# A change to a kernel

A Trainium2 kernel in raw Bass. Each change is traced through the code before it is run; then its result is given, and at the end why.

## The inputs

The reference program's inputs, by name, type and shape:

~~~text
x: float32 [64, 32, 512]
cond_128: float32 [64, 128]
fside_S_0: float32 [32]
L0_cond_W0: float32 [128, 128]
L0_cond_b0: float32 [128]
L0_cond_W1: float32 [128, 128]
L0_cond_b1: float32 [128]
L0_cond_W2: float32 [128, 8]
L0_cond_b2: float32 [8]
L0_cond_weight: float32 [8, 32, 32, 1]
L0_cond_bias_k: float32 [8, 32]
L0_attn_in_proj_w: float32 [10304, 512]
L0_attn_conv_weight: float32 [6144, 4]
L0_attn_conv_bias: float32 [6144]
L0_attn_dt_bias: float32 [64]
L0_attn_A_log: float32 [64]
L0_attn_D: float32 [64]
L0_attn_norm_weight: float32 [4096]
L0_attn_out_proj_w: float32 [512, 4096]
L0_cond2_weight: float32 [32, 8, 9]
L0_cond2_c_weight: float32 [32, 128]
L0_ffn_weight: float32 [512, 512]
L0_ffn_bias: float32 [512]
L0_ffn_centroids: float32 [64, 512]
L0_ffn_assignments: int32 [512]
~~~

## The kernel

This version passes the check below. Parts that the changes do not touch are left out, as marked.

~~~python
from contextlib import ExitStack
import concourse.bass as bass
from concourse import mybir
from concourse.alu_op_type import AluOpType as ALU
F32 = mybir.dt.float32
FR = mybir.dt.float32r
I32 = mybir.dt.int32
ACT = mybir.ActivationFunctionType
AX = mybir.AxisListType
NT = 16
NS = 32
XP = 520
RW = 3
RO = 2
C_ID, C_U, C_GM, C_WM, C_ONE, C_R, C_V, C_B4, C_T16, C_IOTA, C_END = 0, 128, 256, 384, 512, 640, 768, 800, 804, 820, 821
P_CW, P_CB, P_D, P_NW, P_B0, P_B1, P_DTB, P_AL, P_FS, P_END = 0, 192, 240, 272, 304, 305, 306, 307, 308, 309
ATANH = (0.3333333366025886, 0.19999853166420317, 0.14296178984803795, 0.10853288028800023, 0.11612164156967222)
GELU_IN = 128 + 128 + 64 + 8
class Queue:
    def __init__(self, book, step=1):
        self.items, self.book = [], book
    def wait(self, kind, key):
        self.items.append(("wait", kind, key))
    def op(self, fn, kind=None, key=None, step=1):
        if kind is not None:
            events = self.book.setdefault(kind, {})
            assert key not in events, (kind, key)
            events[key] = (len(events) + 1) * step
        self.items.append(("op", fn, kind, step))
    def emit(self, eng, sems):
        seen = {}
        for it in self.items:
            if it[0] == "wait":
                v = self.book[it[1]][it[2]]
                if seen.get(it[1], 0) < v:
                    eng.wait_ge(sems[it[1]], v)
                    seen[it[1]] = v
            else:
                ins = it[1](eng)
                if it[2] is not None:
                    ins.then_inc(sems[it[2]], it[3])
def adaln_attn_ffn_kernel(nc, x, emb, gin, b2, wbank, biask, w_in, w_dt, w_out, prm, cst, cw4, ctxw,
                          w_ffn, b_ffn, asg, x2s, out):
    ctx = ExitStack()
    with ctx:
        def sb(name, shape, dt=F32):
            return ctx.enter_context(nc.sbuf_tensor(name, shape, dt))
        acc = sb("acc", [128, NT, XP])
# ... lines 49 to 52 left out
        oh = sb("oh", [128, 4, 512], FR)
        ol = sb("ol", [128, 4, 512], FR)
        yh = sb("yh", [128, 2, 512], FR)
        yl = sb("yl", [128, 2, 512], FR)
# ... lines 57 to 89 left out
        C = sb("C", [128, C_END])
        P = sb("P", [128, P_END])
        AW = sb("AW", [128, NT, 32])
# ... lines 93 to 102 left out
        PS = ctx.enter_context(nc.psum_tensor("PS", [128, 8, 512], F32))
        PP, PT, PG, PY, PO = (0, 1, 4), 2, 3, (5, 6), (7, 7, 5, 6)
        SEG = (7, 6)
        book = {}
        pe, act, dve, pool, sp = (Queue(book) for _ in range(5))
# ... lines 108 to 111 left out
        def bc(a, *shape):
            return a.to_broadcast(list(shape))
# ... lines 114 to 121 left out
        for T in range(4):
# ... lines 123 to 132 left out
        def load_w(u, m):
            q = 10 * u + m
            if q >= RW:
                qq = q - RW
                sp.wait("w_lo", (qq // 10, qq % 10))
                sp.wait("w_hi", (qq // 10, qq % 10))
            sp.op(lambda e: e.dma_start(rw[:, q % RW, :], w_in[(10 * (u % 8) + m)]), f"ld_w{q % RW}", (u, m), 16)
        def load_o(u, j):
            q = 4 * u + j
            if q >= RO:
                qq = q - RO
                sp.wait("o_lo", (qq // 4, qq % 4))
                sp.wait("o_hi", (qq // 4, qq % 4))
            sp.op(lambda e: e.dma_start(ro[:, q % RO, :], w_out[4 * (u % 8) + j]), f"ld_o{q % RO}", (u, j), 16)
        def split_w_hi(u, m):
            q = 10 * u + m
            act.wait(f"ld_w{q % RW}", (u, m))
            if u >= 1:
                act.wait("proj", (2 * u - 1, m))
            act.op(lambda e: e.copy(wh[:, m, :], rw[:, q % RW, :]), "w_hi", (u, m))
        def split_w_lo(u, m):
            q = 10 * u + m
            pool.wait("w_hi", (u, m))
            pool.op(lambda e: e.tensor_tensor(wl[:, m, :], rw[:, q % RW, :], f(wh[:, m, :]), ALU.subtract), "w_lo", (u, m))
        def split_o_hi(u, j):
            q, c = 4 * u + j, P_NW + 4 * (u % 8) + j
            act.wait(f"ld_o{q % RO}", (u, j))
            if u >= 1:
                act.wait("O", (2 * u - 1, 3))
            act.op(lambda e: e.mul(oh[:, j, :], ro[:, q % RO, :], P[:, c:c + 1]), "o_hi", (u, j))
        def split_o_lo(u, j):
            q, c = 4 * u + j, P_NW + 4 * (u % 8) + j
            dve.wait("o_hi", (u, j))
            dve.op(lambda e: e.scalar_tensor_tensor(out=ol[:, j, :], in0=ro[:, q % RO, :], scalar=P[:, c:c + 1],
                                                    in1=f(oh[:, j, :]), op0=ALU.mult, op1=ALU.subtract), "o_lo", (u, j))
# ... lines 168 to 171 left out
        def keep_busy(times):
            pe.wait("ones", 0)
            for _ in range(times):
                pe.op(lambda e: e.matmul(PS[:, SEG[0], :], yh[:, 0, 0:128], yh[:, 0, :], start=True, stop=True))
# ... lines 176 to 201 left out
        dve.op(lambda e: e.tensor_tensor(lg, PS[0:64, PT, 0:8], b2t, ALU.add), "sx", 0)
        dve.wait("sx", 0)
        dve.op(lambda e: e.tensor_reduce(nm1, lg, AX.X, ALU.max, negate=True), "sx", 1)
        act.wait("sx", 1)
        act.op(lambda e: e.activation(eb, lg, ACT.Exp, bias=nm1, accum_out=sm1), "sxe", 0)
        dve.wait("sxe", 0)
        dve.op(lambda e: e.reciprocal(rc1, sm1), "sx", 2)
        dve.wait("sx", 2)
        dve.op(lambda e: e.tensor_scalar(att, eb, rc1, None, ALU.mult), "sx", 3)
        dve.wait("sx", 3)
        attx = cb[0:64, 1, 0:128].rearrange("p (t k) -> p t k", t=16)
        dve.op(lambda e: e.tensor_tensor(attx, bc(att.rearrange("p (o k) -> p o k", o=1), 64, 16, 8),
                                         bc(C[0:64, C_T16:C_T16 + 16].rearrange("p (t o) -> p t o", o=1), 64, 16, 8),
                                         ALU.mult), "sx", 4)
        keep_busy(6)
        pe.wait("sx", 4)
        pe.wait("ld_bk", 0)
        pe.op(lambda e: e.matmul(PS[:, PY[0], 0:128], C[0:64, C_R:C_R + 128], cb[0:64, 1, 0:128], start=True, stop=True), "mix", 0)
# ... lines 220 to 229 left out
        def mixing_weights_pool(c):
            pool.wait("mx", 0)
            pool.wait("ld_wb", 0)
            tmp = big[:, 1024 * c:1024 * c + 1024].rearrange("p (t o k) -> p t o k", t=4, o=32)
            pool.op(lambda e: e.tensor_tensor(
                tmp, bc(attr[:, 4 * c:4 * c + 4, :].rearrange("p t (o k) -> p t o k", o=1), 128, 4, 32, 8),
                bc(wb.rearrange("p (u o) k -> p u o k", u=1), 128, 4, 32, 8), ALU.mult), "mxp", (c, 8))
            for k in (4, 2, 1):
                dst = tmp[:, :, :, 0:k] if k > 1 else AW[:, 4 * c:4 * c + 4, :].rearrange("p t (o k) -> p t o k", k=1)
                pool.wait("mxp", (c, 2 * k))
                pool.op(lambda e, k=k, dst=dst: e.tensor_tensor(dst, tmp[:, :, :, 0:k], tmp[:, :, :, k:2 * k], ALU.add),
                        "mxp", (c, k))
        def mixing_weights_part(T, c):
            n = c - T
            attp = PS[:, PY[0], 0:128].rearrange("p (t k) -> p t k", t=16)
            tmp = big[:, 256 * T:256 * c].rearrange("p (t o k) -> p t o k", t=n, o=32)
            dve.op(lambda e: e.tensor_tensor(
                tmp, bc(attp[:, T:c, :].rearrange("p t (o k) -> p t o k", o=1), 128, n, 32, 8),
                bc(wb.rearrange("p (u o) k -> p u o k", u=1), 128, n, 32, 8), ALU.mult), "mxt", T)
            dve.wait("mxt", T)
            dve.op(lambda e: e.tensor_reduce(AW[:, T:c, :], tmp, AX.X, ALU.add), "awt", T)
        def bias_split():
            dve.wait("mix", 2)
            dve.op(lambda e: e.tensor_copy(agbh, PS[0:64, PG, 64:96]), "mx", 2)
            dve.wait("mx", 2)
            dve.op(lambda e: e.tensor_tensor(agbl, PS[0:64, PG, 64:96], f(agbh), ALU.subtract), "mx", 3)
# ... lines 256 to 271 left out
        def dt_weights():
            act.wait("ld_wd", 0)
            act.op(lambda e: e.copy(wdh[:, :], cb[:, 0, 0:256]), "wd", 0)
            dve.wait("wd", 0)
            dve.op(lambda e: e.tensor_tensor(wdl[:, :], cb[:, 0, 0:256], f(wdh[:, :]), ALU.subtract), "wdl", 0)
        def decay_rates():
            dve.wait("ld_p", 0)
            dve.op(lambda e: e.tensor_scalar(s4[:, 0:1], P[:, P_AL:P_AL + 1], 80.0, None, ALU.min), "al", 0)
            act.wait("al", 0)
            act.op(lambda e: e.activation(s4[:, 1:2], s4[:, 0:1], ACT.Exp), "rate", 0)
            dve.wait("rate", 0)
            dve.op(lambda e: e.tensor_scalar(scol[:, :], s4[:, 1:2], -1.0, None, ALU.mult), "al", 1)
        def X_bank(T):
            return (PT, PO[0], PY[1], PP[2], PY[0], PO[0], PY[1], PY[0])[T] if T < 8 else PT
# ... lines 286 to 315 left out
        def X_split(T, dst_h=None):
            a = 128 * (T % 8)
            src = PS[:, X_bank(T), :].rearrange("p (k t) -> p k t", k=4)
            act.wait("X", T)
            act.op(lambda e: e.copy(xh[:, :, a:a + 128], src), "xh", T)
            dve.wait("xh", T)
            dve.op(lambda e: e.tensor_tensor(xl[:, :, a:a + 128], src, f(xh[:, :, a:a + 128]), ALU.subtract), "xl", T)
        def D_bank(b):
            return PT if b == 0 else PY[0]
        def D_pe(b, free):
# ... lines 326 to 332 left out
            for k in range(4):
                for w, v in ((wdh, xh), (wdh, xl), (wdl, xh)):
                    fn = lambda e, k=k, w=w, v=v, n=n: e.matmul(PS[0:64, D_bank(b), :], w[:, 64 * k:64 * k + 64],
                                                                v[:, k, a:a + 512], start=(n == 0), stop=(n == 11))
                    pe.op(fn, "D", b) if n == 11 else pe.op(fn)
                    n += 1
        def D_chain(b):
            d, x = PS[:, D_bank(b), 0:256], PS[:, D_bank(b), 256:512]
            bias = P[0:64, P_DTB:P_DTB + 1]
            count = [0]
            def step(fn):
                if count[0]:
                    dve.wait("dch", (b, count[0] - 1))
                dve.op(fn, "dch", (b, count[0]))
                count[0] += 1
            def first():
# ... lines 349 to 360 left out
                dve.wait("de", b)
                step(lambda e: e.tensor_scalar(da[:, :], x, 2.0, None, ALU.add))
            def plus_max():
                dve.wait("dre", (b, 0))
                step(lambda e: e.scalar_tensor_tensor(out=dr[:, :], in0=dr[:, :], scalar=2.0, in1=d, op0=ALU.mult, op1=ALU.add))
            def last():
                dve.wait("al", 1)
                dve.wait("dch", (b, count[0] - 1))
                dve.op(lambda e: e.tensor_scalar(da[:, :], dr[:, :], scol[:, :], -120.0, ALU.mult, ALU.max), "dsp", b)
            fns = [lambda e: e.reciprocal(dr[:, :], da[:, :]),
                   lambda e: e.tensor_tensor(da[:, :], x, dr[:, :], ALU.mult),
                   lambda e: e.tensor_tensor(x, da[:, :], da[:, :], ALU.mult),
                   lambda e: e.tensor_scalar(dr[:, :], x, ATANH[4], None, ALU.mult)]
            fns += [lambda e, c=c: e.scalar_tensor_tensor(out=dr[:, :], in0=dr[:, :], scalar=c, in1=x, op0=ALU.add, op1=ALU.mult)
                    for c in ATANH[3:0:-1]]
            fns.append(lambda e: e.scalar_tensor_tensor(out=x, in0=dr[:, :], scalar=ATANH[0], in1=x, op0=ALU.add, op1=ALU.mult))
            fns.append(lambda e: e.scalar_tensor_tensor(out=dr[:, :], in0=x, scalar=1.0, in1=da[:, :], op0=ALU.add, op1=ALU.mult))
            return [first] + [lambda fn=fn: step(fn) for fn in fns] + [plus_max, last]
        def DT_pe(b, free):
            pe.wait("dsp", b)
            for w in free:
                pe.wait(*w)
            for i, src in enumerate((dr[:, 0:128], dr[:, 128:256], da[:, 0:128], da[:, 128:256])):
                fn = lambda e, i=i, src=src: e.transpose(PS[:, SEG[0], 128 * i:128 * i + 128], src, ident)
                pe.op(fn, "DT", b) if i == 3 else pe.op(fn)
        def DT_split(b):
            a = 4 * (b % 2)
            turned = lambda t: t[:, a:a + 4, :].rearrange("p (r i) c -> p i r c", r=2)
            dt, av_ = (PS[:, SEG[0], k:k + 256].rearrange("p (i r c) -> p i r c", i=2, r=2) for k in (0, 256))
            act.wait("DT", b)
            act.op(lambda e: e.copy(turned(dtt), dt), "dtt", b)
            act.op(lambda e: e.copy(turned(ah), av_), "ah", b)
            dve.wait("ah", b)
            dve.op(lambda e: e.tensor_tensor(turned(al), av_, f(turned(ah)), ALU.subtract), "alo", b)
        shared = [("mx", 3)]
        def who(n):
            return n // 16, (n % 16) // 2, n % 2
        def proj(n, m):
            half, g, tb = who(n)
# ... lines 400 to 403 left out
            if q >= 3:
# ... lines 405 to 407 left out
                else:
                    pe.wait("ev", (pn, pm_))
            elif q == 2:
                pe.wait("xl", 3)
            bank = PP[q % 3]
            i = 0
            for k in range(4):
                for w, v in ((wh, xh), (wh, xl), (wl, xh)):
                    fn = lambda e, k=k, w=w, v=v, i=i: e.matmul(PS[:, bank, :], w[:, m, 128 * k:128 * k + 128],
                                                                v[:, k, a:a + 512], start=(i == 0), stop=(i == 11))
                    pe.op(fn, "proj", (n, m)) if i == 11 else pe.op(fn)
                    i += 1
        def evac(n, m):
            half, g, tb = who(n)
            q = 10 * n + m
            bank = PP[q % 3]
            act.wait("proj", (n, m))
            if m < 6:
# ... lines 426 to 433 left out
                if z == 1 or z == 0:
                    act.wait("wdl", 0)
                act.op(lambda e: e.activation(cb[:, z % 2, :], PS[:, bank, :], ACT.Identity, bias=P[:, P_CB + c:P_CB + c + 1],
                                              scale=P[:, P_CW + 4 * c + 3:P_CW + 4 * c + 4]), "ev", (n, m))
            else:
                act.wait(*(("yg", (n - 1, 3)) if n >= 1 else ("mxp", (3, 1))))
                act.op(lambda e: e.activation(gate[:, m - 6, :], PS[:, bank, :], ACT.Silu), "ev", (n, m))
        def taps(n, m):
            half, g, tb = who(n)
            z, c = 6 * n + m, 6 * g + m
            cv = cb[:, z % 2, :].rearrange("p (s t) -> p s t", t=32)
            pv = PS[:, PP[(10 * n + m) % 3], :].rearrange("p (s t) -> p s t", t=32)
            dve.wait("ev", (n, m))
            for i, d in enumerate((1, 2, 3)):
                w = P[:, P_CW + 4 * c + 3 - d:P_CW + 4 * c + 4 - d]
                dve.op(lambda e, d=d, w=w: e.scalar_tensor_tensor(out=cv[:, :, d:32], in0=pv[:, :, 0:32 - d], scalar=w,
                                                                  in1=cv[:, :, d:32], op0=ALU.mult, op1=ALU.add),
                       "tap", (n, m, i))
                if i < 2:
# ... lines 453 to 468 left out
        def xsd_op(n, j):
            half, g, tb = who(n)
            act.wait("silu", (n, 2 + j))
            act.wait(*(("y", (n - 1, 3)) if n >= 1 else ("mxp", (3, 1))))
            c = P_D + 4 * g + j
            act.op(lambda e: e.mul(xsd[:, j, :], xs[:, j, :], P[:, c:c + 1]), "xsd", (n, j))
        def av(n):
            half, g, tb = who(n)
            b = 2 * half + tb
            pool.wait("dtt", b)
            pool.wait("ah", b)
            pool.wait("alo", b)
            if n >= 1:
                pool.wait("O", (n - 1, 3))
            for src, dst, kind in ((ah, avh, "avh"), (al, avl, "avl")):
                pool.op(lambda e, src=src, dst=dst: e.tensor_tensor(
                    dst.rearrange("p (i h t) -> p i h t", i=4, h=8),
                    bc(f(src[:, 4 * tb:4 * tb + 4, 8 * g:8 * g + 8]).rearrange("p i (h o) -> p i h o", o=1), 128, 4, 8, 32),
                    bc(C[:, C_V:C_V + 32].rearrange("p (a b t) -> p a b t", a=1, b=1), 128, 4, 8, 32), ALU.mult), kind, n)
        def seg(n):
            pe.wait("avh", n)
# ... lines 490 to 493 left out
            for r in range(2):
                if n >= 1:
                    pe.wait("acc", (n - 1, 1 + 2 * r))
                else:
                    pe.wait("xl", 5 + r)
                pe.op(lambda e, r=r: e.matmul(PS[:, SEG[r], :], uf[:, :], avh[:, 512 * r:512 * r + 512], start=True, stop=False))
                pe.op(lambda e, r=r: e.matmul(PS[:, SEG[r], :], uf[:, :], avl[:, 512 * r:512 * r + 512], start=False, stop=True),
                      "seg", (n, r))
        def expo(n):
            for r in range(2):
                act.wait("seg", (n, r))
                if n >= 1:
                    act.wait("M", (n - 1, 3))
                act.op(lambda e, r=r: e.activation(Lt[:, 512 * r:512 * r + 512], PS[:, SEG[r], :], ACT.Exp), "L", (n, r))
        def A(n, i):
# ... lines 509 to 517 left out
            for j in range(4):
                fn = lambda e, j=j: e.transpose(PS[:, PT, 128 * j:128 * j + 128], xs[:, j, a:a + 128], ident)
                pe.op(fn, "T", (n, i)) if j == 3 else pe.op(fn)
            pe.wait(*shared[0])
            shared[0] = ("Gm", (n, i))
            pe.op(lambda e: e.matmul(PS[:, PG, 128 * (i % 2):128 * (i % 2) + 128], Bs[:, a:a + 128], Cs[:, a:a + 128],
                                     start=True, stop=True), "G", (n, i))
        def A_dve(n, i):
            half, g, tb = who(n)
# ... lines 527 to 531 left out
            dve.op(lambda e: e.tensor_tensor(
                dtx[:, r, :].rearrange("p (h c) -> p h c", h=8), PS[:, PT, :].rearrange("p (h c) -> p h c", h=8),
                bc(dtt[:, 4 * tb + i, 8 * g:8 * g + 8].rearrange("p (h o) -> p h o", o=1), 128, 8, 64), ALU.mult), "dtx", (n, i))
            dve.wait("G", (n, i))
            if z >= 2:
                dve.wait("M", divmod(z - 2, 4))
            dve.op(lambda e: e.tensor_tensor(gmt[:, r, :], PS[:, PG, 128 * r:128 * r + 128], C[:, C_GM:C_GM + 128], ALU.mult),
                   "Gm", (n, i))
        def M_dve(n, i):
            r = i % 2
            if i >= 2 or n >= 1:
                dve.wait("Y", divmod(4 * n + i - 2, 4))
            dve.wait("L", (n, i // 2))
            dve.wait("Gm", (n, i))
            dve.op(lambda e: e.tensor_tensor(
                Mb[:, r], bc(Lt[:, 256 * i:256 * i + 256].rearrange("p (h o t) -> p h o t", h=8, o=1), 128, 8, 4, 32),
                bc(gmt[:, r, :].rearrange("p (o q t) -> p o q t", o=1, q=4), 128, 8, 4, 32), ALU.mult), "M", (n, i))
        def Y(n, i):
            z, r = 4 * n + i, i % 2
            pe.wait("M", (n, i))
            pe.wait("dtx", (n, i))
            if i >= 2:
                pe.wait("y", (n, i - 2))
            elif i == 1:
                pe.wait("L", (n, 1))
            elif n >= 1:
                pe.wait("acc", (n - 1, 2))
            if i == 0 and n in block_at:
                pe.wait("dsp", block_at[n])
            for h in range(8):
                c = 64 * (h % 2)
                fn = lambda e, h=h, c=c: e.matmul(PS[c:c + 64, PY[r], 128 * (h // 2):128 * (h // 2) + 128],
                                                  dtx[:, r, 64 * h:64 * h + 64], Mb[:, r, h], start=True, stop=True)
                pe.op(fn, "Y", (n, i)) if h == 7 else pe.op(fn)
        def y_dve(n, i):
            z, r, a = 4 * n + i, i % 2, 128 * i
# ... lines 568 to 577 left out
            dve.op(lambda e: e.tensor_tensor(y[:, r, :].rearrange("p (j t) -> p j t", j=4),
                                             PS[:, PY[r], :].rearrange("p (j t) -> p j t", j=4),
                                             xsd[:, :, a:a + 128], ALU.add), "y", (n, i))
            dve.wait("y", (n, i))
            for m in range(6, 10):
                dve.wait("ev", (n, m))
            if z >= 1:
                dve.wait("yl", divmod(z - 1, 4))
            dve.op(lambda e: e.tensor_tensor(yg[:, :].rearrange("p (j t) -> p j t", j=4),
                                             y[:, r, :].rearrange("p (j t) -> p j t", j=4),
                                             gate[:, :, a:a + 128], ALU.mult), "yg", (n, i))
        def y_act(n, i):
            z, r = 4 * n + i, i % 2
# ... lines 591 to 598 left out
            if z >= 2:
                act.wait("O", divmod(z - 2, 4))
            act.op(lambda e: e.copy(yh[:, r, :], yg[:, :]), "yh", (n, i))
        def y_pool(n, i):
            z, r = 4 * n + i, i % 2
            pool.wait("yq", (n, i))
            if z >= 1:
                pool.wait("ys2", divmod(z - 1, 4))
            pool.op(lambda e: e.tensor_tensor(ysum[:, :], yq[:, 0:256], yq[:, 256:512], ALU.add), "ys1", (n, i))
            pool.wait("ys1", (n, i))
            if z >= 2:
                pool.wait("S", divmod(z - 2, 4))
            pool.op(lambda e: e.tensor_tensor(yss[:, r, :], ysum[:, 0:128], ysum[:, 128:256], ALU.add), "ys2", (n, i))
            pool.wait("yh", (n, i))
            pool.op(lambda e: e.tensor_tensor(yl[:, r, :], yg[:, :], f(yh[:, r, :]), ALU.subtract), "yl", (n, i))
        def S(n, i):
            z, r = 4 * n + i, i % 2
            pe.wait("ys2", (n, i))
            pe.wait(*shared[0])
            shared[0] = ("var", (n, i))
            pe.op(lambda e: e.matmul(PS[:, PG, 256 + 128 * r:384 + 128 * r], yss[:, r, :], C[:, C_ONE:C_ONE + 128],
                                     start=True, stop=True), "S", (n, i))
        def rstd_dve(n, i):
            z, r = 4 * n + i, i % 2
            dve.wait("S", (n, i))
            if z >= 4:
                dve.wait("rs", divmod(z - 4, 4))
            dve.op(lambda e: e.tensor_scalar(vr[:, i:i + 1], PS[:, PG, 256 + 128 * r:257 + 128 * r], 1.0 / 512.0, 1e-5,
                                             ALU.mult, ALU.add), "var", (n, i))
        def rstd_pool(n, i):
            z = 4 * n + i
            pool.wait("var", (n, i))
            pool.wait("mh", 0)
            if z >= 4:
                pool.wait("acc", divmod(z - 4, 4))
            pool.op(lambda e: e.tensor_tensor(rs[:, i:i + 1], vr[:, i:i + 1], mh[:, 0:1], ALU.pow), "rs", (n, i))
        def O(n, i):
            z, r, u = 4 * n + i, i % 2, n // 2
            pe.wait("yh", (n, i))
            pe.wait("yl", (n, i))
            pe.wait("o_lo", (u, 3))
            if i == 0:
                pe.wait("L", (n, 0))
            elif i == 1:
                pe.wait("acc", (n, 0))
            else:
                pe.wait("y", (n, i))
            if i == 0 and n in block_at:
                pe.wait("ah", block_at[n])
                pe.wait("alo", block_at[n])
            q = 0
            for j in range(4):
                for v, w in ((yh, oh), (yh, ol), (yl, oh)):
                    fn = lambda e, j=j, v=v, w=w, q=q: e.matmul(PS[:, PO[i], :], v[:, r, 128 * j:128 * j + 128], w[:, j, :],
                                                                start=(q == 0), stop=(q == 11))
                    pe.op(fn, "O", (n, i)) if q == 11 else pe.op(fn)
                    q += 1
        def add_out(n, i):
            half, g, tb = who(n)
            T, r = 8 * half + 4 * tb + i, i % 2
            dve.wait("O", (n, i))
            dve.wait("rs", (n, i))
            dve.wait("X", T)
            if n >= 2 and g >= 1:
                dve.wait("acc", (n - 2, i))
            dve.op(lambda e: e.scalar_tensor_tensor(out=acc[:, T, 4:516], in0=PS[:, PO[i], :], scalar=rs[:, i:i + 1],
                                                    in1=acc[:, T, 4:516], op0=ALU.mult, op1=ALU.add), "acc", (n, i))
        dve.wait("ld_wb", 0)
        dve.wait("mx", 0)
# ... lines 668 to 672 left out
        for T in range(4):
            if T < 3:
                X_dve(T + 1)
            X_pe(T, [("mx", 1)] if T else [("sx", 0)])
            X_split(T)
            split_w_hi(0, T)
# ... lines 679 to 686 left out
        def X_tile(T, n):
            free = [{4: ("cxm", 0), 5: ("xl", 1), 6: ("xl", 2), 7: ("xl", 4)}.get(T, ("xl", T - 1))]
            if n >= 1:
                free.append(("dtx", (n - 1, 3)))
            X_pe(T, free)
            X_split(T)
        def stage(n):
# ... lines 694 to 696 left out
            for m in range(10 if real else 7):
                lag = 1
                if b is not None and 0 <= m - lag <= 3:
                    X_dve(4 * b + m - lag)
                if prev:
                    when = dict(O=(1, 3, 4, 5), rstd=(2, 4, 5, 6), acc=(2, 4, 5, 6)) if real else dict(O=(1, 2, 3, 4), rstd=(2, 3, 4, 5),
                                                                                                   acc=(2, 3, 4, 5))
                    at = lambda kind: [i for i in range(4) if when[kind][i] == m]
                    for i in at("rstd"):
                        rstd_dve(n - 1, i)
# ... lines 707 to 711 left out
                    if m <= 1:
                        A_dve(n - 1, m + 2)
                        M_dve(n - 1, m + 2)
                    for i in at("acc"):
                        add_out(n - 1, i)
                if real:
# ... lines 718 to 732 left out
                if real:
                    proj(n, m)
                    if n == 0 and m == 0:
                        D_pe(0, [("xl", 0)])
                    evac(n, m)
                    if n == 0 and m < 6:
                        split_w_hi(0, m + 4)
                        split_w_lo(0, m + 4)
# ... lines 741 to 747 left out
                    if m in (7, 8):
                        xsd_op(n, m - 5)
                    if n % 2 == 0 and 5 <= m <= 8:
                        split_o_hi(n // 2, m - 5)
                    if n % 2 == 0 and m >= 6:
                        split_o_lo(n // 2, m - 6)
                    if n % 2 == 1 and n < NS - 1:
                        split_w_hi(n // 2 + 1, m)
                        split_w_lo(n // 2 + 1, m)
                if n == 0 and m in (2, 3):
                    mixing_weights_pool(m)
                if n == 0 and m == 5:
                    DT_pe(0, [("xl", 5)])
                    DT_split(0)
                if b is not None:
                    if 1 <= m - lag <= 4:
                        X_tile(4 * b + m - 1 - lag, n)
                    if m == 6:
                        D_pe(b, [("acc", (n - 1, 2))] if n >= 1 else [("xl", 7)])
                        chain.extend(D_chain(b))
                if prev:
# ... lines 769 to 774 left out
                if real:
# ... lines 776 to 778 left out
                    if m >= 7:
                        A(n, m - 7)
                    if m == 9:
                        Y(n, 0)
                        Y(n, 1)
                        if b is not None:
                            DT_pe(b, [("L", (n, 0))])
                            DT_split(b)
                if prev and m == 0:
                    A(n - 1, 3)
                if n == NS:
                    if m == 4:
                        one_hot()
                    if m <= 3:
                        weights2(m)
                    if m >= 2:
                        second(m - 2)
        end_n = NS - 1
        def last_acc(T):
            return ("acc", (16 * (T // 8) + 14 + (T // 4) % 2, T % 4))
        def store_x2(T):
            sp.wait(*last_acc(T))
            sp.wait("pad", 1)
            sp.op(lambda e: e.dma_start(x2s[T], acc[:, T, :]), f"sx{T // 4}", T, 16)
        def G_of(T):
            w = (wh, wl)[(T % 4) // 2][:, :, :].rearrange("p a b -> p (a b)").bitcast(F32)
            return w[:, 2068 * (T % 2):2068 * (T % 2) + 2068].rearrange("p (b c) -> p b c", b=4)
        def load_G(T):
            sp.wait(f"sx{T // 4}", 4 * (T // 4) + 3)
            if T < 4:
                sp.wait("proj", (end_n, 4 if T % 2 == 0 else 8))
            else:
                sp.wait("cv", T - 4)
            for j in range(4):
                src = bass.AP(x2s.tensor, T * 128 * XP + j, [[XP, 32], [32 * XP, 4], [1, 517]])
                sp.op(lambda e, j=j, src=src: e.dma_start(G_of(T)[32 * j:32 * j + 32], src), f"ld_G{T % 4}", (T, j), 16)
        xhf = xh[:, :, :].rearrange("p a b -> p (a b)")
        xlf = xl[:, :, :].rearrange("p a b -> p (a b)")
        fh = xhf[:, 0:2304].rearrange("p (k c) -> p k c", k=4)
        fl = xlf[:, 0:2304].rearrange("p (k c) -> p k c", k=4)
        rwf = rw[:, :, :].rearrange("p a b -> p (a b)")
        rof = ro[:, :, :].rearrange("p a b -> p (a b)")
        raws = (rwf[:, 0:576], rwf[:, 576:1152], rof[:, 0:576], rwf[:, 0:576])
        bB = pb[:, :]
        asi, asf, ohf = xs[0:64, 2, :].bitcast(I32), xs[0:64, 3, :], Lt[0:64, 0:512]
        def x3_slot(f32r, T):
            return f32r[:, 2304 + 512 * (T % 3):2816 + 512 * (T % 3)]
        for u in range(16):
            if u == 0:
                for m in range(early, 10):
                    load_w(0, m)
            for j in range(4):
                load_o(u, j)
            if u < 15:
                for m in range(10):
                    load_w(u + 1, m)
            if u == 8:
                for T in range(8):
                    store_x2(T)
        sp.wait("w_lo", (15, 9))
        for k in (0, 1):
            sp.op(lambda e, k=k: e.dma_start(raws[k], w_ffn[k]), f"ld_f{k}", 0, 16)
        sp.wait("o_lo", (15, 3))
        sp.op(lambda e: e.dma_start(raws[2], w_ffn[2]), "ld_f2", 0, 16)
        load_G(0)
        load_G(2)
        load_G(1)
        load_G(3)
        sp.wait("fl", 0)
        sp.op(lambda e: e.dma_start(raws[3], w_ffn[3]), "ld_f3", 0, 16)
        sp.wait("silu", (end_n, 5))
        sp.op(lambda e: e.dma_start(bB, b_ffn), "ld_bf", 0, 16)
        sp.wait("T", (end_n, 3))
        for j in range(4):
            sp.wait("xsd", (end_n, j))
        sp.op(lambda e: e.dma_start(asi, asg), "ld_as", 0, 16)
        for T in range(8, 12):
            store_x2(T)
        def weights2(k):
            act.wait(f"ld_f{k}", 0)
            act.wait("proj", (end_n, 9))
            act.op(lambda e: e.copy(fh[:, k, :], raws[k]), "fh", k)
            pool.wait("fh", k)
            pool.op(lambda e: e.tensor_tensor(fl[:, k, :], raws[k], f(fh[:, k, :]), ALU.subtract), "fl", k)
        def one_hot():
            dve.wait("ld_as", 0)
            dve.op(lambda e: e.tensor_copy(asf, asi), "oh0", 0)
            dve.wait("oh0", 0)
            dve.wait("M", (end_n, 3))
            dve.op(lambda e: e.tensor_scalar(ohf, asf, C[0:64, C_IOTA:C_IOTA + 1], None, ALU.is_equal), "oh1", 0)
            dve.op(lambda e: e.memset(pmx[:, :], 0.0), "pm", -1)
        spots = [big[:, 2048 + 512 * T:2560 + 512 * T] for T in range(14)] + [dtx[:, 0, :], dtx[:, 1, :]]
        qs = sb("qs", [128, NT])
        def conv2(T):
            bank = PP[T % 2]
            pe.wait(f"ld_G{T % 4}", (T, 3))
            if T >= 2:
                pe.wait("x3", T - 2)
            else:
                pe.wait("ev", (end_n, 8 + T))
            G = G_of(T)
            for q, off in enumerate((0, 4, 5)):
                for b in range(4):
                    fn = lambda e, q=q, b=b, off=off: e.matmul(PS[32 * b:32 * b + 32, bank, :], w4[:, q, :],
                                                               G[:, b, off:off + 512], start=(q == 0), stop=(q == 2))
                    pe.op(fn, "cv", T) if (q == 2 and b == 3) else pe.op(fn)
        def x3_act(T):
            act.wait("cv", T)
            if T >= 2:
                act.wait("xt", T - 2)
            else:
                act.wait("T", (end_n, 3))
            act.op(lambda e: e.activation(xs[:, T % 2, :], PS[:, PP[T % 2], :], ACT.Identity, bias=cxb[:, T:T + 1]), "x3", T)
        def turn(T):
            pe.wait("x3", T)
            if T >= 1:
                pe.wait("x3l", T - 1)
            else:
                pe.wait("dtx", (end_n, 3))
            for k in range(4):
                fn = lambda e, k=k: e.transpose(PS[:, PT, 128 * k:128 * k + 128], xs[:, T % 2, 128 * k:128 * k + 128], ident)
                pe.op(fn, "xt", T) if k == 3 else pe.op(fn)
        def x3_split(T):
            act.wait("xt", T)
            if T >= 3:
                act.wait("ff", T - 3)
            act.op(lambda e: e.copy(x3_slot(xhf, T), PS[:, PT, :]), "x3h", T)
            dve.wait("x3h", T)
            dve.op(lambda e: e.tensor_tensor(x3_slot(xlf, T), PS[:, PT, :], f(x3_slot(xhf, T)), ALU.subtract), "x3l", T)
        FB = ((SEG[0], PP[2]), PY)
        def ffn(T):
            banks = FB[T % 2]
            pe.wait("x3l", T)
            pe.wait("fl", 3)
            if T >= 2:
                pe.wait("dn", (T - 2, 1))
            else:
                pe.wait("acc", (end_n, 1) if T == 0 else (end_n, 3))
            for c in range(2):
                q = 0
                for k in range(4):
                    for v, w in ((xhf, fh), (xhf, fl), (xlf, fh)):
                        fn = lambda e, k=k, v=v, w=w, q=q, c=c: e.matmul(
                            PS[:, banks[c], 0:288], x3_slot(v, T)[:, 128 * k:128 * k + 128],
                            w[:, k, 288 * c:288 * c + 288], start=(q == 0), stop=(q == 11))
                        pe.op(fn, "ff", T) if (q == 11 and c == 1) else pe.op(fn)
                        q += 1
        def ffn_ops(T):
            r = T % 2
            banks = FB[r]
            lgt = PS[:, banks[1], 224:288]
            nm, sx, rc = s4[:, 2 + r:3 + r], s4[:, 4 + r:5 + r], s4[:, 6 + r:7 + r]
            d = spots[T]
            dve.wait("ff", T)
            if T >= 1:
                dve.wait("fn", T - 1)
                dve.wait("q", T - 1)
            dve.op(lambda e: e.tensor_reduce(s4[:, 0:1], lgt, AX.X, ALU.max), "fm", T)
            dve.wait("fm", T)
            dve.op(lambda e: e.tensor_scalar(nm, s4[:, 0:1], -10.0, None, ALU.mult), "fn", T)
            act.wait("fn", T)
            if T >= 2:
                act.wait("pm", T - 2)
                act.wait("qm", T - 2)
            act.op(lambda e: e.activation(ex[:, r, :], lgt, ACT.Exp, bias=nm, scale=10.0, accum_out=sx), "se", T)
            dve.wait("ld_bf", 0)
            if T == 0:
                dve.wait("yh", (end_n, 3))
                dve.wait("Y", (end_n, 3))
            dve.op(lambda e: e.tensor_tensor(d[:, 0:288], PS[:, banks[0], 0:288], bB[:, 0:288], ALU.add), "dn", (T, 0))
            dve.wait("se", T)
            dve.op(lambda e: e.tensor_tensor(d[:, 288:512], PS[:, banks[1], 0:224], bB[:, 288:512], ALU.add), "dn", (T, 1))
            dve.op(lambda e: e.reciprocal(rc, sx), "frc", T)
            dve.wait("frc", T)
            dve.op(lambda e: e.tensor_scalar(ex[:, r, :], ex[:, r, :], rc, None, ALU.mult), "pp", T)
            dve.wait("pp", T)
            dve.wait("pm", T - 1)
            dve.op(lambda e: e.tensor_tensor(pmx[:, :], pmx[:, :], ex[:, r, :], ALU.max), "pm", T)
            dve.op(lambda e: e.tensor_reduce(s4[:, 1:2], ex[:, r, :], AX.X, ALU.max), "qm", T)
            dve.wait("qm", T)
            dve.op(lambda e: e.tensor_scalar(qs[:, T:T + 1], s4[:, 1:2], 0.01, None, ALU.is_gt), "q", T)
            dve.wait("q", T)
            dve.op(lambda e: e.scalar_tensor_tensor(out=d, in0=d, scalar=qs[:, T:T + 1], in1=acc[:, T, 4:516],
                                                    op0=ALU.mult, op1=ALU.add), "res", T)
        def second(step):
            if step < NT:
                conv2(step)
                x3_act(step)
            if 1 <= step <= NT:
                turn(step - 1)
                x3_split(step - 1)
            if 2 <= step <= NT + 1:
                ffn(step - 2)
                ffn_ops(step - 2)
            if step == 5:
                for T in range(12, 16):
                    store_x2(T)
            if step + 4 < NT:
                load_G(step + 4)
        for n in range(NS + 1):
            stage(n)
        for step in range(5, NT + 2):
            second(step)
        pe.wait("pm", NT - 1)
        pe.wait("x3l", NT - 1)
        pe.op(lambda e: e.transpose(PS[0:64, PT, 0:128], pmx[:, :], ident), "pt", 0)
        dve.wait("pt", 0)
        csel = gmt[0:64, 0, 0:128]
        dve.op(lambda e: e.tensor_reduce(sm[:, 40:41], PS[0:64, PT, 0:128], AX.X, ALU.max), "cs", 0)
        dve.wait("cs", 0)
        dve.op(lambda e: e.tensor_scalar(csel, bc(sm[:, 40:41], 64, 128), 0.01, None, ALU.is_gt), "cs", 1)
        pe.wait("cs", 1)
        pe.wait("oh1", 0)
        pe.wait("var", (end_n, 3))
        pe.op(lambda e: e.matmul(PS[:, PG, :], csel, ohf, start=True, stop=True), "rsel", 0)
        dve.wait("rsel", 0)
        for T in range(NT):
            dve.wait("res", T)
            dve.wait(f"sx{T // 4}", 4 * (T // 4) + 3)
            dve.op(lambda e, T=T: e.copy_predicated(acc[:, T, 4:516], PS[:, PG, :].bitcast(I32), spots[T]), "fin", T)
            sp.wait("fin", T)
            sp.op(lambda e, T=T: e.dma_start(out[T], acc[:, T, 4:516]), "st", T, 16)
        sp.wait("st", NT - 1)
        sems = {k: ctx.enter_context(nc.semaphore("s_" + k)) for k in book}
        block = ctx.enter_context(nc.Block())
        block.sync(lambda e: sp.emit(e, sems))
        block.tensor(lambda e: pe.emit(e, sems))
        block.scalar(lambda e: act.emit(e, sems))
        block.vector(lambda e: dve.emit(e, sems))
        block.gpsimd(lambda e: pool.emit(e, sems))
def kernel(x, cond_128, fside_S_0, L0_cond_W0, L0_cond_b0, L0_cond_W1, L0_cond_b1, L0_cond_W2, L0_cond_b2,
           L0_cond_weight, L0_cond_bias_k, L0_attn_in_proj_w, L0_attn_conv_weight, L0_attn_conv_bias, L0_attn_dt_bias,
           L0_attn_A_log, L0_attn_D, L0_attn_norm_weight, L0_attn_out_proj_w, L0_cond2_weight, L0_cond2_c_weight,
           L0_ffn_weight, L0_ffn_bias, L0_ffn_centroids, L0_ffn_assignments):
    import numpy as np
    import concourse.bacc as bacc
    from concourse.bass_utils import run_bass_kernel_spmd
    A = np.asarray
    cat = np.concatenate
    xa = A(x).reshape(16, 128, 512)
    embT = A(cond_128).T
    gin = cat([A(L0_cond_W0), A(L0_cond_W1), embT, A(L0_cond_W2)], axis=1)
    b2 = np.tile(A(L0_cond_b2)[None, :], (64, 1))
    wbank = np.tile(A(L0_cond_weight)[..., 0].transpose(2, 1, 0).reshape(32, 256), (4, 1))
    wi = A(L0_attn_in_proj_w)
    def lay(rows):
        return wi[rows].T.reshape(4, 128, 128).transpose(1, 0, 2).reshape(128, 512)
    rows = []
    for g in range(8):
        rows += [8192 + 128 * g, 9216 + 128 * g] + [4096 + 512 * g + 128 * j for j in range(4)] + [512 * g + 128 * j for j in range(4)]
    w_in = np.stack([lay(slice(r, r + 128)) for r in rows])
    w_dt = wi[10240:10304].T.reshape(4, 128, 64).transpose(1, 0, 2).reshape(128, 256)
    w_out = A(L0_attn_out_proj_w).T.reshape(32, 128, 512)
    cw, cb = A(L0_attn_conv_weight), A(L0_attn_conv_bias)
    cc = []
    for g in range(8):
        cc += [4096 + 128 * g, 5120 + 128 * g] + [512 * g + 128 * j for j in range(4)]
    cwp = np.stack([cw[c:c + 128] for c in cc], axis=1).reshape(128, 192)
    cbp = np.stack([cb[c:c + 128] for c in cc], axis=1)
    Dp = np.repeat(A(L0_attn_D), 64).reshape(32, 128).T
    nw = A(L0_attn_norm_weight).reshape(32, 128).T
    dtb = np.tile(A(L0_attn_dt_bias), 2)[:, None]
    alog = np.tile(A(L0_attn_A_log), 2)[:, None]
    prm = cat([cwp, cbp, Dp, nw, A(L0_cond_b0)[:, None], A(L0_cond_b1)[:, None], dtb, alog, np.tile(A(fside_S_0), 4)[:, None]], axis=1)
    p = np.arange(128)
    s = p % 32
    seq = p // 32
    same = seq[:, None] == seq[None, :]
# ... lines 1047 to 1060 left out
    wt = np.tile(w2.transpose(1, 2, 0), (4, 1, 1))
    cw4 = np.concatenate([np.stack([wt[:, j], wt[:, 4 + j], wt[:, 8]], axis=1) for j in range(4)]).reshape(128, 96)
    ctxw = np.tile(A(L0_cond2_c_weight).T, (1, 4))
    w_ffn = cat([A(L0_ffn_weight).T, A(L0_ffn_centroids).T], axis=1).reshape(4, 128, 576)
    b_ffn = np.tile(cat([A(L0_ffn_bias), np.zeros(64, np.float32)])[None, :], (128, 1))
    asg = np.tile(A(L0_ffn_assignments)[None, :], (64, 1))
    arrays = dict(x=xa, emb=embT, gin=gin, b2=b2, wbank=wbank, biask=A(L0_cond_bias_k), w_in=w_in, w_dt=w_dt, w_out=w_out,
                  prm=prm, cst=cst, cw4=cw4, ctxw=ctxw, w_ffn=w_ffn, b_ffn=b_ffn, asg=asg)
    nc = bacc.Bacc("TRN2", target_bir_lowering=False, num_devices=1, dynamic_dma_scratch_size=1024)
    maps, args = {}, []
    for name, a in arrays.items():
        a = np.ascontiguousarray(a)
        maps[f"in_{name}"] = a
        args.append(nc.dram_tensor(f"in_{name}", a.shape, mybir.dt.from_np(a.dtype), kind="ExternalInput").ap())
    o = nc.dram_tensor("out_x", (16, 128, 512), F32, kind="ExternalOutput").ap()
    x2s = nc.dram_tensor("x2s", (16, 128, XP), F32, kind="Internal").ap()
    adaln_attn_ffn_kernel(nc, *args, x2s, o)
    r = run_bass_kernel_spmd(nc, [maps], core_ids=[0])
    return r.results[0]["out_x"].reshape(64, 32, 512)
~~~

## The check

Each version is built for the chip and then run in the instruction-level simulator with its race detector on. The run must end, and the outputs must be finite and agree with the reference within bounds. A version can fail by a data race, a semaphore race, a deadlock, NaN or inf, wrong values, a read of memory that it has not written, or a refusal by the build. The simulator fills memory that was never written with NaN and refuses most reads of bytes that still belong to an earlier tile.

## Change 1, to the kernel above

~~~diff
--- before.py
+++ after.py
@@ -821,8 +821,13 @@
         raws = (rwf[:, 0:576], rwf[:, 576:1152], rof[:, 0:576], rwf[:, 0:576])
         bB = pb[:, :]
         asi, asf, ohf = xs[0:64, 2, :].bitcast(I32), xs[0:64, 3, :], Lt[0:64, 0:512]
-        def x3_slot(f32r, T):
-            return f32r[:, 2304 + 512 * (T % 3):2816 + 512 * (T % 3)]
+        LATE = 10
+        def x3_slot(high, T):
+            if T < LATE:
+                return (xhf if high else xlf)[:, 2304 + 512 * (T % 3):2816 + 512 * (T % 3)]
+            if T < LATE + 4:
+                return (oh if high else ol)[:, T - LATE, :]
+            return (yh if high else yl)[:, T - LATE - 4, :]
         for u in range(16):
             if u == 0:
                 for m in range(early, 10):
@@ -900,36 +905,54 @@
                 pe.op(fn, "xt", T) if k == 3 else pe.op(fn)
         def x3_split(T):
             act.wait("xt", T)
-            if T >= 3:
-                act.wait("ff", T - 3)
-            act.op(lambda e: e.copy(x3_slot(xhf, T), PS[:, PT, :]), "x3h", T)
+            if T >= LATE:
+                act.wait("O", (end_n, 3))
+            elif T >= 3:
+                act.wait("ff", (T - 3, 0))
+            act.op(lambda e: e.copy(x3_slot(True, T), PS[:, PT, :]), "x3h", T)
             dve.wait("x3h", T)
-            dve.op(lambda e: e.tensor_tensor(x3_slot(xlf, T), PS[:, PT, :], f(x3_slot(xhf, T)), ALU.subtract), "x3l", T)
+            dve.op(lambda e: e.tensor_tensor(x3_slot(False, T), PS[:, PT, :], f(x3_slot(True, T)), ALU.subtract), "x3l", T)
         FB = ((SEG[0], PP[2]), PY)
-        def ffn(T):
-            banks = FB[T % 2]
+        def ffn_bank(T, c):
+            if c == 0 and T >= LATE + 2:
+                return (PP[0], PP[1], FB[0][1], FB[1][1])[T - LATE - 2]
+            return FB[T % 2][c]
+        def ffn(T, c):
+            bank = ffn_bank(T, c)
             pe.wait("x3l", T)
             pe.wait("fl", 3)
-            if T >= 2:
-                pe.wait("dn", (T - 2, 1))
+            if c == 0 and T >= LATE + 4:
+                pe.wait("dn", (T, 1))
+            elif c == 0 and T >= LATE + 2:
+                pe.wait("x3", T + 2)
+            elif T >= 2:
+                pe.wait("dn", (T - 2, c))
             else:
                 pe.wait("acc", (end_n, 1) if T == 0 else (end_n, 3))
-            for c in range(2):
-                q = 0
-                for k in range(4):
-                    for v, w in ((xhf, fh), (xhf, fl), (xlf, fh)):
-                        fn = lambda e, k=k, v=v, w=w, q=q, c=c: e.matmul(
-                            PS[:, banks[c], 0:288], x3_slot(v, T)[:, 128 * k:128 * k + 128],
-                            w[:, k, 288 * c:288 * c + 288], start=(q == 0), stop=(q == 11))
-                        pe.op(fn, "ff", T) if (q == 11 and c == 1) else pe.op(fn)
-                        q += 1
+            q = 0
+            for k in range(4):
+                for v, w in ((True, fh), (True, fl), (False, fh)):
+                    fn = lambda e, k=k, v=v, w=w, q=q: e.matmul(
+                        PS[:, bank, 0:288], x3_slot(v, T)[:, 128 * k:128 * k + 128],
+                        w[:, k, 288 * c:288 * c + 288], start=(q == 0), stop=(q == 11))
+                    pe.op(fn, "ff", (T, c)) if q == 11 else pe.op(fn)
+                    q += 1
+        def dense(T, c):
+            a, b = ((0, 288), (288, 512))[c]
+            dve.wait("ff", (T, c))
+            if T == 0:
+                dve.wait("yh", (end_n, 3))
+                dve.wait("Y", (end_n, 3))
+            if c == 1:
+                dve.wait("se", T)
+            dve.op(lambda e: e.tensor_tensor(spots[T][:, a:b], PS[:, ffn_bank(T, c), 0:b - a], bB[:, a:b], ALU.add), "dn", (T, c))
         def ffn_ops(T):
             r = T % 2
             banks = FB[r]
             lgt = PS[:, banks[1], 224:288]
             nm, sx, rc = s4[:, 2 + r:3 + r], s4[:, 4 + r:5 + r], s4[:, 6 + r:7 + r]
             d = spots[T]
-            dve.wait("ff", T)
+            dve.wait("ff", (T, 1))
             if T >= 1:
                 dve.wait("fn", T - 1)
                 dve.wait("q", T - 1)
@@ -942,12 +965,9 @@
                 act.wait("qm", T - 2)
             act.op(lambda e: e.activation(ex[:, r, :], lgt, ACT.Exp, bias=nm, scale=10.0, accum_out=sx), "se", T)
             dve.wait("ld_bf", 0)
-            if T == 0:
-                dve.wait("yh", (end_n, 3))
-                dve.wait("Y", (end_n, 3))
-            dve.op(lambda e: e.tensor_tensor(d[:, 0:288], PS[:, banks[0], 0:288], bB[:, 0:288], ALU.add), "dn", (T, 0))
-            dve.wait("se", T)
-            dve.op(lambda e: e.tensor_tensor(d[:, 288:512], PS[:, banks[1], 0:224], bB[:, 288:512], ALU.add), "dn", (T, 1))
+            if T < LATE:
+                dense(T, 0)
+            dense(T, 1)
             dve.op(lambda e: e.reciprocal(rc, sx), "frc", T)
             dve.wait("frc", T)
             dve.op(lambda e: e.tensor_scalar(ex[:, r, :], ex[:, r, :], rc, None, ALU.mult), "pp", T)
@@ -958,6 +978,8 @@
             dve.wait("qm", T)
             dve.op(lambda e: e.tensor_scalar(qs[:, T:T + 1], s4[:, 1:2], 0.01, None, ALU.is_gt), "q", T)
             dve.wait("q", T)
+            if T >= LATE:
+                return
             dve.op(lambda e: e.scalar_tensor_tensor(out=d, in0=d, scalar=qs[:, T:T + 1], in1=acc[:, T, 4:516],
                                                     op0=ALU.mult, op1=ALU.add), "res", T)
         def second(step):
@@ -968,7 +990,9 @@
                 turn(step - 1)
                 x3_split(step - 1)
             if 2 <= step <= NT + 1:
-                ffn(step - 2)
+                ffn(step - 2, 1)
+                if step - 2 < LATE:
+                    ffn(step - 2, 0)
                 ffn_ops(step - 2)
             if step == 5:
                 for T in range(12, 16):
@@ -979,6 +1003,8 @@
             stage(n)
         for step in range(5, NT + 2):
             second(step)
+        for T in range(LATE, LATE + 2):
+            ffn(T, 0)
         pe.wait("pm", NT - 1)
         pe.wait("x3l", NT - 1)
         pe.op(lambda e: e.transpose(PS[0:64, PT, 0:128], pmx[:, :], ident), "pt", 0)
@@ -987,18 +1013,40 @@
         dve.op(lambda e: e.tensor_reduce(sm[:, 40:41], PS[0:64, PT, 0:128], AX.X, ALU.max), "cs", 0)
         dve.wait("cs", 0)
         dve.op(lambda e: e.tensor_scalar(csel, bc(sm[:, 40:41], 64, 128), 0.01, None, ALU.is_gt), "cs", 1)
+        ffn(LATE + 2, 0)
         pe.wait("cs", 1)
         pe.wait("oh1", 0)
         pe.wait("var", (end_n, 3))
         pe.op(lambda e: e.matmul(PS[:, PG, :], csel, ohf, start=True, stop=True), "rsel", 0)
-        dve.wait("rsel", 0)
-        for T in range(NT):
+        for T in range(LATE + 3, NT):
+            ffn(T, 0)
+        rsel = PS[:, PG, :]
+        def stored(T, kind):
+            sp.wait(kind, T)
+            sp.op(lambda e: e.dma_start(out[T], acc[:, T, 4:516]), "st", T, 16)
+        def finish(T):
+            dve.wait("rsel", 0)
             dve.wait("res", T)
             dve.wait(f"sx{T // 4}", 4 * (T // 4) + 3)
-            dve.op(lambda e, T=T: e.copy_predicated(acc[:, T, 4:516], PS[:, PG, :].bitcast(I32), spots[T]), "fin", T)
-            sp.wait("fin", T)
-            sp.op(lambda e, T=T: e.dma_start(out[T], acc[:, T, 4:516]), "st", T, 16)
-        sp.wait("st", NT - 1)
+            dve.op(lambda e: e.copy_predicated(acc[:, T, 4:516], rsel.bitcast(I32), spots[T]), "fin", T)
+            stored(T, "fin")
+        def finish_late(T):
+            d = spots[T]
+            dense(T, 0)
+            dve.wait("rsel", 0)
+            dve.wait("dn", (T, 0))
+            dve.op(lambda e: e.scalar_tensor_tensor(out=d, in0=d, scalar=qs[:, T:T + 1], in1=rsel, op0=ALU.mult, op1=ALU.mult), "sel", T)
+            pool.wait("sel", T)
+            pool.wait(f"sx{T // 4}", 4 * (T // 4) + 3)
+            pool.op(lambda e: e.tensor_tensor(acc[:, T, 4:516], acc[:, T, 4:516], d, ALU.add), "add", T)
+            stored(T, "add")
+        for T in range(4):
+            finish(T)
+        for T in range(LATE, NT):
+            finish_late(T)
+            finish(T - LATE + 4)
+        for T in range(NT):
+            sp.wait("st", T)
         sems = {k: ctx.enter_context(nc.semaphore("s_" + k)) for k in book}
         block = ctx.enter_context(nc.Block())
         block.sync(lambda e: sp.emit(e, sems))
~~~

### Trace

1. Hunks in order.
 - `x3_slot(high, T)`: T<10 stays in `xh`/`xl` at 2304+512*(T%3). T=10..13 uses `oh`/`ol` rows 0..3, and T=14,15 uses `yh`/`yl` rows 0,1.
 - `x3_split`: waits for `O` or for `ff (T-3, 0)`.
 - `ffn(T, c)` is one half per call, with `ffn_bank`, new waits and `ff` keyed (T,c).
 - `dense` takes the two `dn` adds. `ffn_ops` skips half 0 and `res` from T=10.
 - `second` issues half 1, then half 0 if T<10.
 - Tail: late half 0 calls on PE, then `finish`, `finish_late`, new semaphores `sel` and `add`, a reordered `st`, and final waits over all T.

2. Slots. For T=10..15, could `oh`, `ol`, `yh`, `yl` still be read? The last readers are the O matmuls and the splits that fed them. `act.wait("O", (end_n, 3))` covers the last matmul, and each O waited for `yh`, `yl` and `o_lo`. The `xl`-side write follows `dve.wait("x3h", T)`. For T=9 the slot is that of T=6, and PE issues (6,1) before (6,0), so `ff (6,0)` covers both readers. Slots 10 to 15 have no later writer, so the late half 0 may read them at the end.

3. Banks, with FB = ((7,4),(5,6)). Half 0 of T=10 uses 7 and waits for `dn (8,0)`, that bank's last reader. T=11 uses 5 after `dn (9,0)`. T=12 uses PP[0]=0, last written by conv2(14) and read by `x3 14`, which is awaited. T=13 uses 1 after `x3 15`. T=14 uses 4, which holds its own logits: `fm` and `se` precede `dn (14,1)`, the latter through `dve.wait("se", T)`, and `pe.wait("dn", (14,1))` follows. T=15 uses 6 after `dn (15,1)`. Half 1 of T=2 waits for `dn (0,1)`, the right bank. T=0 and T=1 keep their old waits for both halves. No collision is visible.

4. Could the split waits form a cycle? PE after the loop runs (10,0), (11,0), `pt`, (12,0), `rsel`, (13,0), (14,0), (15,0). DVE runs `dn (10,1)`..`(15,1)` without needing any late half 0, then `pm 15`, `cs`, then `finish`. (10,0) and (11,0) need only `dn (8,0)` and `(9,0)`, which are issued inside the loop. `rsel` needs `cs 1`, which needs `pt`, behind already satisfiable waits. `finish_late(15)` needs `ff (15,0)`, which needs `dn (15,1)`, long done. There is no cycle.

5. Counts on `dn` and `ff`: keys are numbered in each engine's issue order. DVE order is (0,0),(0,1)...(9,1),(10,1)...(15,1),(10,0)...(15,0), all from one strict-FIFO engine. PE matmuls complete in program order. A count therefore names one event in both.

6. Does T=0 still see its `yh` and `Y` waits before writing `spots[0]`? `dense(0, 0)` holds them and runs first. For T>=10 those waits have already passed on the same queue. `dve.wait("ld_bf", 0)` stays ahead of both adds.

7. Late arithmetic. `sel` computes d*qs*rsel with `rsel` in PSUM as the only PSUM tensor input, and `qs` is an SBUF scalar. `rsel` is the product of 0/1 `csel` with a one-hot, so it is 0 or 1, and acc + d*qs*rsel equals the old predicated choice. The `dn (T,0)` wait also exceeds `dn (T,1)`, and `q` was awaited in `ffn_ops`. Pool's add has all operands in SBUF, which its lack of PSUM access demands. It waits for `sel`, and for `sx` against the x2s store that reads `acc`. The store of `out[T]` waits for `add`. The values hold.

8. Stores. `stored` is called for T = 0,1,2,3,10,4,11,5,12,6,13,7,14,8,15,9. The book gives `st` values 0→16, 1→32, 2→48, 3→64, 10→80, 4→96, 11→112, 5→128, and so on to 15→240 and 9→256. The old code had one wait, `sp.wait("st", NT - 1)`, which was then the full total.

9. The new end is `for T in range(NT): sp.wait("st", T)`. Emission with `seen` gives waits for 16, 32, 48, 64, 96, 128, 160, 192, 224, 256; T=10..15 emit nothing. All sixteen DMAs have been issued before the first of these waits, with no `st` wait between them. What can meet `st >= 16`? Each DMA posts its increments as its engines finish. The Trainium skill's DMA page says completion is not FIFO per issuing engine, and warns that two DMAs in flight sharing one semaphore let a wait pass on the other's increments. So 16 can be reached by parts of store 0 and parts of store 1 or 2. Does the last wait rescue the output? 256 is the full sum, so no data is lost, but the intermediate waits remain ones that different increments can meet.

10. Does the unchanged code contain the same pattern? `ld_w{q % RW}` and `ld_o{q % RO}` use one semaphore per slot. `sx{T // 4}` is awaited only at its group total. `ld_G{T % 4}` is awaited only at (T,3), before the next four are issued behind `cv`. No partial count over DMAs in flight is visible among the printed waits, so the new loop is the first.

11. Left out: A_dve, D_chain, D_pe, X_dve, X_pe, evac, first, kernel, proj, seg, side_inputs, silu, stage, taps, y_act and y_dve are only partly printed, and nothing above rests on them.

12. Weighing: slots, banks, counts, order and arithmetic close in steps 2 to 7. The one fault is the run of partial `st` waits. The detector should report it on the sync queue as a semaphore race, although the final data would be right. The uncertainty is whether waits that guard nothing but the end are reported.

Verdict before the run: it fails with a semaphore race (chance of passing: 27 in 100).

### Result

The version failed with a semaphore race.

~~~text
SemaphoreRace: SP (I-897) waits for semaphore $228 s_st >= 16, which can be met by SP (I-861) (incremented it to 16) and also by SP (I-891) (incremented it to 256): on hardware the wait may pass after either.
~~~

## Trying a fix

Step 9 found it: I-897 is the wait for store 0 at 16, I-861 a store counted to 16, I-891 store 9 counted to 256. One wait must cover every store; key LATE - 1, issued last, gives that total, whereas NT - 1 gives only 240.

~~~diff
--- before.py
+++ after.py
@@ -1046,6 +1046,5 @@
             finish_late(T)
             finish(T - LATE + 4)
-        for T in range(NT):
-            sp.wait("st", T)
+        sp.wait("st", LATE - 1)
         sems = {k: ctx.enter_context(nc.semaphore("s_" + k)) for k in book}
         block = ctx.enter_context(nc.Block())
~~~

The queue now emits one wait, for 256, and the sixteen stores post exactly 256 in all, so no subset can meet it and no store remains unawaited. The constant rests on finish(9) being the last call. The first message may have hidden a second fault among the late halves or the Pool add, but slots, banks and counts agree in steps 2 to 7, which makes a pass likely. Chance of passing: 90 in 100.

The patched version passed the check.

The run confirms that one wait at the full total of `st` satisfies the check; the patched version was not run on a chip. It removes the partial waits that the check refused, after which nothing was issued. The failing list also ended with the wait for 256, so the program ends at the same point as before and only the check is satisfied. `LATE - 1` is right only while `finish(9)` is the last call of `stored`, so reordering the closing loop would require a new key. The printed code shows no other wait to mend.

## Why change 1 failed

The deciding rule is in the Trainium skill's DMA page: completion is not FIFO per issuing engine, and two DMAs in flight on one semaphore can fill each other's count. Before the change, `sp.wait("st", NT - 1)` was safe because the stores were issued in T order, so that key held the total.

A chip would likely not be harmed (not run): nothing sits between these waits, and 256 still closes the list.

The trace in hindsight. Steps 8 and 9 decided it, and both hold: the order of issue, then the partial waits over stores in flight. The result settles step 12's doubt, whether waits that guard only the end are reported: they are. The patched version's pass agrees, for the simulator, with the closings of steps 2 to 7, since it keeps those slots, banks and arithmetic.

To carry over. When a change reorders DMAs that share one semaphore, recount each key's value, since the highest index need no longer be the last one issued. Then check every wait on it, even at the very end, for increments that it does not count. Such an increment is safe when it is ordered after the wait, or after the increments that the wait counted; it races when it is ordered after neither, as here with stores in flight together.
